# A change to a kernel

A Trainium2 kernel in Tile for eight cores. Each change is traced through the code before it is run; then its result is given, and at the end why.

## The inputs

From the reference program:

~~~python
kernel_name = 'mk_conv_seq_d1_conv_nhwc512_91566b'
~~~

The reference program's inputs, by name, type and shape, before any split over the cores:

~~~text
x: bfloat16 [8, 30, 30, 512]
L0_conv_w_q: bfloat16 [512, 512]
L0_conv_b_q: bfloat16 [512]
L0_conv_w_k: bfloat16 [512, 512]
L0_conv_b_k: bfloat16 [512]
L0_conv_w_v: bfloat16 [512, 512]
L0_conv_b_v: bfloat16 [512]
L0_conv_w_o: bfloat16 [512, 512]
L0_conv_b_o: bfloat16 [512]
L0_conv_dist_bias: bfloat16 [60, 8]
L0_conv_dir_bias: bfloat16 [16, 8]
L0_conv_ln1_g: bfloat16 [512]
L0_conv_ln1_b: bfloat16 [512]
L0_conv_w1: bfloat16 [512, 2048]
L0_conv_b1: bfloat16 [2048]
L0_conv_w2: bfloat16 [2048, 512]
L0_conv_b2: bfloat16 [512]
L0_conv_ln2_g: bfloat16 [512]
L0_conv_ln2_b: bfloat16 [512]
~~~

## The kernel

This version passes the check below. Lines that stand in the diff are not repeated here, as marked.

~~~python
import numpy as np
import ml_dtypes
# ... lines 3 to 8 stand in the diff
ALU = mybir.AluOpType
AX = mybir.AxisListType
G = 30
S = G * G
D = 512
NH = 8
DK = 64
FF = 2048
EPS = 1e-5
KT = 120
NKT = 8
SP = KT * NKT
BL = 450
OFF = (0, 128, 256, 322)
# ... lines 23 to 37 stand in the diff
    ri = (ang / (2.0 * np.pi) * 16.0).astype(np.int64) % 16
    ri = np.where((dh == 0) & (dw == 0), 0, ri)
    ok = (np.abs(dh) < G) & (np.abs(dw) < G)
    oh = np.zeros((76, TR, PITCH), np.float32)
    for i in range(TR):
        for j in range(PITCH):
            if ok[i, j]:
                oh[di[i, j], i, j] = 1.0
                oh[60 + ri[i, j], i, j] = 1.0
# ... lines 47 to 317 stand in the diff
~~~

## The check

Each version is built for the chip and then run in the instruction-level simulator with its race detector on. The run must end, and the outputs must be finite and agree with the reference within bounds. A version can fail by a data race, a semaphore race, a deadlock, NaN or inf, wrong values, a read of memory that it has not written, or a refusal by the build. The simulator fills memory that was never written with NaN and refuses most reads of bytes that still belong to an earlier tile. Tile gives a tile its slot at its first write; tiles of one tag take their slots in the order in which the code first writes them, while other ready work may be reordered; a deadlock over slots is found when the kernel is built.

## Change 1, to the kernel above

~~~diff
--- before.py
+++ after.py
@@ -3,6 +3,7 @@
 import concourse.bass as bass
 import concourse.tile as tile
 from concourse import mybir
+from concourse.replica_groups import get_cc_xor_peer_info
 BF = mybir.dt.bfloat16
 F32 = mybir.dt.float32
 AF = mybir.ActivationFunctionType
@@ -23,15 +24,18 @@
 PITCH = 60
 TR = 62
 TN = TR * PITCH
-MR = 43
-ML = MR * PITCH
+ML = 43 * PITCH
+MLQ = 58 * PITCH
+BIAS_MAX = 8.0
+INV_MIN, INV_MAX = 4e-31, 1.1e26
+GOOD = 2 * 128 * 64 + 2 * 76 * NH
 def input_shard_spec():
     return {"x": (("core_a", "core_b", "hbm"), None, None, None)}
-def _one_hot_bias_table():
+def _one_hot_bias_table(sign):
     a = np.arange(TR)[:, None]
     b = np.arange(PITCH)[None, :]
-    dh = a - 29 + 0 * b
-    dw = b - 29 + 0 * a
+    dh = sign * (a - 29) + 0 * b
+    dw = sign * (b - 29) + 0 * a
     dist = np.sqrt(dh.astype(np.float64) ** 2 + dw.astype(np.float64) ** 2)
     di = np.minimum(dist.astype(np.int64), 59)
     ang = np.arctan2(dh.astype(np.float64), dw.astype(np.float64)) + np.pi
@@ -47,271 +51,420 @@
     return oh.reshape(76, TN).astype(ml_dtypes.bfloat16)
 def kernel(tc, ins, outs):
     nc = tc.nc
-    x = ins["x"].rearrange("b h w d -> (b h w) d")
-    out = outs[0].rearrange("b h w d -> b (h w) d")
-    W = {k[len("L0_conv_"):]: v for k, v in ins.items() if k != "x"}
-    onehot_d = nc.inline_tensor(_one_hot_bias_table(), "bias_onehot")
-    ident_d = nc.inline_tensor(np.eye(128, dtype=np.float32).astype(ml_dtypes.bfloat16), "ident128")
-    tab_d = nc.dram_tensor("bias_exp_table", [NH, TN], BF)
-    land_d = nc.dram_tensor("landing", [8, 8, 128, D], BF)
-    def bcast(v, n):
-        h = v[:]
-        return bass.AP(h.tensor, h.offset, [[0, n], [1, D]])
-    def colvec(v, n):
-        return v[:].rearrange("(n p) -> p n", p=128)
     with (
         tc.sbuf_pool(name="const", bufs=1) as cp,
         tc.sbuf_pool(name="big", bufs=1) as bp,
         tc.sbuf_pool(name="lap", bufs=1) as lp,
-        tc.sbuf_pool(name="mbuf", bufs=2) as mp,
-        tc.sbuf_pool(name="pbuf", bufs=3) as pp,
+        tc.sbuf_pool(name="lap2", bufs=1) as l2,
         tc.sbuf_pool(name="work", bufs=2) as wp,
         tc.sbuf_pool(name="small", bufs=4) as sp,
         tc.psum_pool(name="psS", bufs=2) as psS,
         tc.psum_pool(name="psC", bufs=2) as psC,
         tc.psum_pool(name="psM", bufs=2) as psM,
+        tc.manual_schedule(engines={mybir.EngineType.PE, mybir.EngineType.SP}),
     ):
-        ident = cp.tile([128, 128], BF, name="ident")
-        nc.sync.dma_start(ident[:], ident_d[:])
-        xs = lp.tile([KT, NKT, D], BF, name="xs", offset=0)
-        for t in range(0, 6, 2):
-            nc.sync.dma_start(xs[:, t:t + 2, :], x[t * KT:(t + 2) * KT, :].rearrange("(t p) d -> p t d", p=KT))
-        nc.sync.dma_start(xs[:, 6, :], x[6 * KT:7 * KT, :])
-        nc.sync.dma_start(xs[0:60, 7, :], x[7 * KT:S, :])
-        wq = lp.tile([128, 4, D], BF, name="wq", offset=24576)
-        wk = lp.tile([128, 4, D], BF, name="wk", offset=28672)
-        wv = lp.tile([128, 4, D], BF, name="wv", offset=32768)
-        wo = bp.tile([128, 4, D], BF, name="wo")
-        for t_, n_ in ((wq, "w_q"), (wk, "w_k")):
-            nc.scalar.dma_start(t_[:], W[n_][:, :].rearrange("(k p) n -> p k n", p=128))
-        tabs = cp.tile([76, NH], BF, name="tabs")
-        nc.scalar.dma_start(tabs[0:60, :], W["dist_bias"][:, :])
-        nc.scalar.dma_start(tabs[60:76, :], W["dir_bias"][:, :])
-        oh = lp.tile([76, TN], BF, name="oh", offset=8192)
-        nc.scalar.dma_start(oh[:], onehot_d[:])
-        nc.scalar.dma_start(wv[:], W["w_v"][:, :].rearrange("(k p) n -> p k n", p=128))
-        def vec128(name, n):
-            raw = cp.tile([128, n], BF, name=name + "_r")
-            nc.gpsimd.dma_start(raw[:], colvec(W[name], n))
-            v = cp.tile([128, n], F32, name=name + "_c")
-            nc.gpsimd.tensor_copy(v[:], raw[:])
-            return v
-        def row128(name):
-            v = cp.tile([128, D], BF, name=name + "_b")
-            nc.gpsimd.dma_start(v[:], bcast(W[name], 128))
-            return v
-        bq = vec128("b_q", 4)
-        bk = vec128("b_k", 4)
-        bv = row128("b_v")
-        bqs = cp.tile([128, 4], F32, name="bqs")
-        nc.gpsimd.tensor_scalar_mul(bqs[:], bq[:], 0.125)
-        KE = bp.tile([128, NH, SP], BF, name="KE")
-        nc.gpsimd.memset(KE[:], 0.0)
-        VA = bp.tile([KT, NKT, NH, DK + 1], BF, name="VA")
-        nc.vector.memset(VA[:, 7, :, :], 0.0)
-        nc.vector.memset(VA[:, 0:7, :, DK:DK + 1], 1.0)
-        nc.vector.memset(VA[0:60, 7, :, DK:DK + 1], 1.0)
-        bo = row128("b_o")
-        g1 = vec128("ln1_g", 4)
-        b1l = vec128("ln1_b", 4)
-        bf1 = vec128("b1", 16)
-        g1r, b1r, b2r = row128("ln1_g"), row128("ln1_b"), row128("b2")
-        g2r, b2l = row128("ln2_g"), row128("ln2_b")
-        b12 = cp.tile([128, D], BF, name="b12")
-        nc.gpsimd.tensor_tensor(b12[:], b1r[:], b2r[:], ALU.add)
-        epsm = cp.tile([128, 1], F32, name="epsm")
-        nc.gpsimd.memset(epsm[:], -0.5)
-        ones = cp.tile([KT, KT], F32, name="ones")
-        nc.vector.memset(ones[:], -1.0 / KT)
-        xr = bp.tile([128, 8, D], BF, name="xr")
-        xT = lp.tile([128, 4, S], BF, name="xT", offset=36864)
+        _body(tc, nc, ins, outs, cp, bp, lp, l2, wp, sp, psS, psC, psM)
+def _body(tc, nc, ins, outs, cp, bp, lp, l2, wp, sp, psS, psC, psM):
+    x = ins["x"].rearrange("b h w d -> (b h w) d")
+    out = outs[0].rearrange("b h w d -> b (h w) d")
+    W = {k[len("L0_conv_"):]: v for k, v in ins.items() if k != "x"}
+    onehot_d = nc.inline_tensor(_one_hot_bias_table(1), "bias_onehot")
+    onehot_q_d = nc.inline_tensor(_one_hot_bias_table(-1), "bias_onehot_by_query")
+    ident_d = nc.inline_tensor(np.eye(128, dtype=np.float32).astype(ml_dtypes.bfloat16), "ident128")
+    tab_d = nc.dram_tensor("bias_exp_table", [NH, TN], BF)
+    tabq_d = nc.dram_tensor("bias_table_by_query", [NH, TN], F32)
+    ctx_d = nc.dram_tensor("ctx_rows", [S, D], BF)
+    ident = cp.tile([128, 128], BF, name="ident")
+    nc.scalar.dma_start(ident[:], ident_d[:])
+    xs = lp.tile([KT, NKT, D], BF, name="xs", offset=0)
+    for t in range(0, 6, 2):
+        nc.sync.dma_start(xs[:, t:t + 2, :], x[t * KT:(t + 2) * KT, :].rearrange("(t p) d -> p t d", p=KT))
+    nc.sync.dma_start(xs[:, 6, :], x[6 * KT:7 * KT, :])
+    nc.sync.dma_start(xs[0:60, 7, :], x[7 * KT:S, :])
+    def weight(pool, name, n, **kw):
+        w = pool.tile([128, W[name].shape[0] // 128, n], BF, name="t_" + name, **kw)
+        return w, W[name][:, :].rearrange("(k p) n -> p k n", p=128)
+    wq, wq_d = weight(lp, "w_q", D, offset=24576)
+    wk, wk_d = weight(lp, "w_k", D, offset=28672)
+    wv, wv_d = weight(lp, "w_v", D, offset=32768)
+    wo, wo_d = weight(bp, "w_o", D)
+    w1, w1_d = weight(bp, "w1", FF)
+    oh = lp.tile([76, TN], BF, name="oh", offset=8192)
+    nc.scalar.dma_start(wq[:], wq_d)
+    tabs = cp.tile([76, NH], BF, name="tabs")
+    nc.scalar.dma_start(tabs[0:60, :], W["dist_bias"][:, :])
+    nc.scalar.dma_start(tabs[60:76, :], W["dir_bias"][:, :])
+    nc.scalar.dma_start(wk[:], wk_d)
+    nc.sync.dma_start(oh[:], onehot_d[:])
+    nc.sync.dma_start(wv[:], wv_d)
+    def colvec(v):
+        return v[:].rearrange("(n p) -> p n", p=128)
+    def vec128(name, n, eng):
+        raw = cp.tile([128, n], BF, name=name + "_r")
+        eng.dma_start(raw[:], colvec(W[name]))
+        v = cp.tile([128, n], F32, name=name + "_c")
+        nc.gpsimd.tensor_copy(v[:], raw[:])
+        return v
+    def row128(name, eng):
+        v = cp.tile([128, D], BF, name=name + "_b")
+        h = W[name][:]
+        eng.dma_start(v[:], bass.AP(h.tensor, h.offset, [[0, 128], [1, D]]))
+        return v
+    bq = vec128("b_q", 4, nc.gpsimd)
+    bk = vec128("b_k", 4, nc.gpsimd)
+    bv = row128("b_v", nc.gpsimd)
+    bqs = cp.tile([128, 4], F32, name="bqs")
+    nc.gpsimd.tensor_scalar_mul(bqs[:], bq[:], 0.125)
+    KE = l2.tile([128, NH, SP], BF, name="KE", offset=0)
+    Q = l2.tile([128, 4, S], BF, name="Q", offset=15360)
+    VA = l2.tile([KT, NKT, NH, DK + 1], BF, name="VA", offset=22560)
+    for p in range(4):
+        nc.vector.memset(KE[64:128, 2 * p, :], 0.0)
+        nc.vector.memset(KE[0:64, 2 * p + 1, :], 0.0)
+        nc.vector.memset(KE[0:64, 2 * p, S:SP], 0.0)
+        nc.vector.memset(KE[64:128, 2 * p + 1, S:SP], 0.0)
+    nc.gpsimd.memset(VA[:, 7, :, :], 0.0)
+    nc.gpsimd.memset(VA[:, 0:7, :, DK:DK + 1], 1.0)
+    nc.gpsimd.memset(VA[0:60, 7, :, DK:DK + 1], 1.0)
+    powm = cp.tile([128, 1], F32, name="powm")
+    nc.gpsimd.memset(powm[:], -0.5)
+    ones = cp.tile([KT, KT], F32, name="ones")
+    nc.vector.memset(ones[:], -1.0 / KT)
+    xT = lp.tile([128, 4, S], BF, name="xT", offset=36864)
+    for t in range(NKT):
+        n = KT if t < 7 else 60
+        ps = psM.tile([128, 4, 128], BF, name="ps_t", tag="mm")
+        for k in range(4):
+            nc.tensor.transpose(ps[:, k, 0:n], xs[0:n, t, k * 128:(k + 1) * 128], ident[0:n, 0:n])
+        dst, src = xT[:, :, t * KT:t * KT + n], ps[:, :, 0:n]
+        if t % 2 == 0:
+            nc.vector.tensor_copy(dst, src)
+        else:
+            nc.scalar.activation(dst, src, AF.Copy)
+    nshift = cp.tile([KT, NH], F32, name="nshift")
+    def proj_q(p, b):
+        c = slice(b * BL, (b + 1) * BL)
+        ps = psM.tile([128, 512], F32, name="ps_q", tag="mm")
+        for k in range(4):
+            nc.tensor.matmul(ps[:, 0:BL], wq[:, k, p * 128:(p + 1) * 128], xT[:, k, c], start=(k == 0), stop=(k == 3))
+        if p == 0:
+            nc.scalar.activation(Q[:, p, c], ps[:, 0:BL], AF.Identity, bias=bqs[:, p:p + 1], scale=0.125)
+        else:
+            nc.vector.tensor_scalar(Q[:, p, c], ps[:, 0:BL], 0.125, bqs[:, p:p + 1], ALU.mult, ALU.add)
+    def proj_k(p, b):
+        c = slice(b * BL, (b + 1) * BL)
+        ps = psM.tile([128, 512], F32, name="ps_k", tag="mm")
+        for k in range(4):
+            nc.tensor.matmul(ps[:, 0:BL], wk[:, k, p * 128:(p + 1) * 128], xT[:, k, c], start=(k == 0), stop=(k == 3))
+        nc.vector.tensor_scalar_add(KE[0:64, 2 * p, c], ps[0:64, 0:BL], bk[0:64, p:p + 1])
+        if p == 0:
+            nc.scalar.activation(KE[64:128, 2 * p + 1, c], ps[64:128, 0:BL], AF.Identity, bias=bk[64:128, p:p + 1])
+        else:
+            nc.vector.tensor_scalar_add(KE[64:128, 2 * p + 1, c], ps[64:128, 0:BL], bk[64:128, p:p + 1])
+    top = {}
+    def shift_max(p):
+        top[p] = sp.tile([KT, 2], F32, name="cs", tag="cs")
+        ps = psM.tile([128, 2, 128], F32, name="ps_e", tag="mm")
+        for e in range(2):
+            nc.tensor.matmul(ps[0:KT, e, :], KE[:, 2 * p + e, KT:2 * KT], Q[:, p, 0:128], start=True, stop=True)
+        nc.vector.tensor_reduce(top[p][:], ps[0:KT, :, :], AX.X, ALU.max)
+    def shift_mean(p):
+        ps = psM.tile([128, 512], F32, name="ps_c", tag="mm")
+        nc.tensor.matmul(ps[0:KT, 0:2], ones[:], top[p][:], start=True, stop=True)
+        nc.vector.tensor_copy(nshift[:, 2 * p:2 * p + 2], ps[0:KT, 0:2])
+    def v_tile(t):
+        n = KT if t < 7 else 60
+        ps = psM.tile([128, 512], F32, name="ps_v", tag="mm")
+        for k in range(4):
+            nc.tensor.matmul(ps[0:n, :], xT[:, k, t * KT:t * KT + n], wv[:, k, :], start=(k == 0), stop=(k == 3))
+        nc.vector.tensor_tensor(VA[0:n, t, :, 0:DK], ps[0:n, :].rearrange("p (h d) -> p h d", h=NH),
+                                bv[0:n, :].rearrange("p (h d) -> p h d", h=NH), ALU.add)
+    te = lp.tile([NH, TN], BF, name="te", offset=16384)
+    def bias_table(c):
+        ps = psS.tile([128, 2, 512], F32, name="ps_b", tag="s")
+        for s in range(2):
+            o = (2 * c + s) * 465
+            nc.tensor.matmul(ps[0:NH, s, 0:465], tabs[:], oh[:, o:o + 465], start=True, stop=True)
+        nc.scalar.activation(te[:, 2 * c * 465:(2 * c + 2) * 465].rearrange("h (s n) -> h s n", s=2),
+                             ps[0:NH, :, 0:465], AF.Exp)
+    proj_q(0, 0)
+    proj_k(0, 0)
+    for c in range(4):
+        bias_table(c)
+    nc.sync.dma_start(tab_d[:], te[:])
+    shift_max(0)
+    proj_q(0, 1)
+    proj_k(0, 1)
+    shift_mean(0)
+    th = tab_d[:]
+    def bias_tile(h, b):
+        m = l2.tile([KT, ML], BF, name="M", tag="M", offset=30880, bufs=4)
+        first = 15 * PITCH * (1 - b)
+        nc.sync.dma_start(m[:], bass.AP(th.tensor, th.offset + h * TN + first, [[PITCH, 4], [1, G], [1, ML]]))
+        return m
+    RL = cp.tile([128, 16, 4], F32, name="RL")
+    def part(b, h, u, P, m):
+        ps = psS.tile([128, 2, 512], F32, name="ps_s", tag="s")
+        for s in range(2):
+            t = 2 * u + s
+            nc.tensor.matmul(ps[0:KT, s, 0:BL], KE[:, h, t * KT:(t + 1) * KT], Q[:, h // 2, b * BL:(b + 1) * BL],
+                             start=True, stop=True)
+        pv = P[:, 2 * u:2 * u + 2, :]
+        nc.scalar.activation(pv, ps[0:KT, :, 0:BL], AF.Exp, bias=nshift[:, h:h + 1])
+        o0 = (8 * u + 14) * PITCH + 29
+        mv = bass.AP(m.tensor, m.offset + o0, [list(m.ap[0]), [4 * PITCH, 2], [-PITCH, 15], [-1, G]])
+        p4 = pv.rearrange("p s (a c) -> p s a c", c=G)
+        nc.vector.tensor_tensor(p4, p4, mv, ALU.mult)
+    ctx = bp.tile([128, 8, D], BF, name="ctx")
+    pend = []
+    def drain_one():
+        C, b, h, P, i = pend.pop(0)
+        if C[0] is None:
+            C[0] = psC.tile([128, 4, DK + 1], F32, name="C", tag="c")
+        o = OFF[i]
+        c = C[0]
         for t in range(NKT):
-            n = KT if t < 7 else 60
-            ps = psM.tile([128, 4, 128], BF, name="ps_t", tag="mm")
+            nc.tensor.matmul(c[:, i, :], P[:, t, o:o + 128], VA[:, t, h, :], start=(t == 0), stop=(t == NKT - 1))
+        if i == 3:
+            r = RL[:, b * 8 + h, :]
+            nc.vector.reciprocal(r, c[:, :, DK])
+            rb = bass.AP(r.tensor, r.offset, [list(r.ap[0]), list(r.ap[1]), [0, DK]])
+            nc.vector.tensor_tensor(ctx[:, 4 * b:4 * b + 4, h * DK:(h + 1) * DK], c[:, :, 0:DK], rb, ALU.mult)
+    def layer_norm_stats(y):
+        st = sp.tile([128, 6], F32, name="st", tag="st")
+        nc.vector.bn_stats(st[:], y)
+        mv = sp.tile([128, 2], F32, name="mv", tag="mv")
+        nc.vector.bn_aggr(mv[:], st[:])
+        rs = sp.tile([128, 1], F32, name="rs", tag="rs")
+        nc.gpsimd.tensor_scalar_add(rs[:], mv[:, 1:2], EPS)
+        nc.gpsimd.tensor_tensor(rs[:], rs[:], powm[:], ALU.pow)
+        return mv, rs
+    z1 = bp.tile([128, 8, D], BF, name="z1")
+    res = bp.tile([128, 8, D], BF, name="res")
+    aT = bp.tile([128, 4, S], BF, name="aT")
+    xr = bp.tile([128, 8, D], BF, name="xr")
+    cTs = {}
+    def oproj_t(j, eng=None):
+        ps = psM.tile([128, 4, 128], BF, name="ps_ct", tag="mm")
+        for k in range(4):
+            nc.tensor.transpose(ps[:, k, :], ctx[:, j, k * 128:(k + 1) * 128], ident[:])
+        cTs[j] = wp.tile([128, 4, 128], BF, name="cT", tag="cT")
+        if eng is nc.vector:
+            nc.vector.tensor_copy(cTs[j][:], ps[:])
+        else:
+            nc.scalar.activation(cTs[j][:], ps[:], AF.Copy)
+    def oproj_m(j):
+        cT = cTs.pop(j)
+        ps = psM.tile([128, 512], F32, name="ps_o", tag="mm")
+        for k in range(4):
+            nc.tensor.matmul(ps[:], cT[:, k, :], wo[:, k, :], start=(k == 0), stop=(k == 3))
+        y = wp.tile([128, D], F32, name="y", tag="y")
+        nc.vector.tensor_tensor(y[:], ps[:], xr[:, j, :], ALU.add)
+        mv, rs = layer_norm_stats(y[:])
+        nc.vector.tensor_scalar(z1[:, j, :], y[:], mv[:, 0:1], rs[:], ALU.subtract, ALU.mult)
+    def residual(b):
+        for j in range(4 * b, 4 * b + 4):
+            nc.gpsimd.tensor_tensor(res[:, j, :], z1[:, j, :], vecs["g1r"][:], ALU.mult)
+            nc.gpsimd.tensor_tensor(res[:, j, :], res[:, j, :], vecs["b12"][:], ALU.add)
+    def to_features(b):
+        for k in range(4):
+            ps = psC.tile([128, 512], BF, name="ps_at", tag="c")
+            for i, o in enumerate(OFF):
+                nc.tensor.transpose(ps[:, o:o + 128], z1[:, 4 * b + i, k * 128:(k + 1) * 128], ident[:])
+            nc.vector.tensor_scalar(aT[:, k, b * BL:(b + 1) * BL], ps[:, 0:BL], vecs["g1"][:, k:k + 1],
+                                    vecs["b1l"][:, k:k + 1], ALU.mult, ALU.add)
+    def ffn1(b, hT, f):
+        ps = psS.tile([128, 2, 512], F32, name="ps_h", tag="s")
+        for e in range(2):
             for k in range(4):
-                nc.tensor.transpose(ps[:, k, 0:n], xs[0:n, t, k * 128:(k + 1) * 128], ident[0:n, 0:n])
-            dst, src = xT[:, :, t * KT:t * KT + n], ps[:, :, 0:n]
-            if t % 2 == 0:
-                nc.vector.tensor_copy(dst, src)
-            else:
-                nc.scalar.activation(dst, src, AF.Copy)
-        Q = bp.tile([128, 4, S], BF, name="Q")
-        def proj_qk(p):
-            ps = psS.tile([128, 2, 512], F32, name="ps_q", tag="s")
-            for b in range(2):
-                for k in range(4):
-                    nc.tensor.matmul(ps[:, b, 0:BL], wq[:, k, p * 128:(p + 1) * 128], xT[:, k, b * BL:(b + 1) * BL],
-                                     start=(k == 0), stop=(k == 3))
-            nc.scalar.activation(Q[:, p, :].rearrange("q (b n) -> q b n", b=2), ps[:, :, 0:BL], AF.Identity,
-                                 bias=bqs[:, p:p + 1], scale=0.125)
-            ps = psS.tile([128, 2, 512], F32, name="ps_k", tag="s")
-            for b in range(2):
-                for k in range(4):
-                    nc.tensor.matmul(ps[:, b, 0:BL], wk[:, k, p * 128:(p + 1) * 128], xT[:, k, b * BL:(b + 1) * BL],
-                                     start=(k == 0), stop=(k == 3))
-            nc.vector.tensor_scalar_add(KE[0:64, 2 * p, 0:S].rearrange("q (b n) -> q b n", b=2), ps[0:64, :, 0:BL], bk[0:64, p:p + 1])
-            nc.scalar.activation(KE[64:128, 2 * p + 1, 0:S].rearrange("q (b n) -> q b n", b=2), ps[64:128, :, 0:BL], AF.Identity,
-                                 bias=bk[64:128, p:p + 1])
-        def bias_table():
-            te = lp.tile([NH, TN], BF, name="te", offset=16384)
-            for c in range(4):
-                ps = psS.tile([128, 2, 512], F32, name="ps_b", tag="s")
+                nc.tensor.matmul(ps[:, e, 0:BL], w1[:, k, (f + e) * 128:(f + e + 1) * 128], aT[:, k, b * BL:(b + 1) * BL],
+                                 start=(k == 0), stop=(k == 3))
+            nc.scalar.activation(hT[:, f + e, :], ps[:, e, 0:BL], AF.Gelu, bias=vecs["bf1"][:, f + e:f + e + 1])
+    def ffn2(hT, j):
+        o = OFF[j % 4]
+        ps = psM.tile([128, 512], F32, name="ps_f", tag="mm")
+        for f in range(16):
+            nc.tensor.matmul(ps[:], hT[:, f, o:o + 128], w2[:, f, :], start=(f == 0), stop=(f == 15))
+        y = wp.tile([128, D], F32, name="y2", tag="y")
+        nc.vector.tensor_tensor(y[:], ps[:], res[:, j, :], ALU.add)
+        mv, rs = layer_norm_stats(y[:])
+        z = wp.tile([128, D], BF, name="z2", tag="z2")
+        nc.vector.tensor_scalar(z[:], y[:], mv[:, 0:1], rs[:], ALU.subtract, ALU.mult)
+        nc.vector.tensor_tensor(z[:], z[:], vecs["g2r"][:], ALU.mult)
+        fin = wp.tile([128, D], BF, name="fin", tag="fin", bufs=4)
+        nc.vector.tensor_tensor(fin[:], z[:], vecs["b2l"][:], ALU.add)
+        return fin
+    vecs = {}
+    def load_vecs():
+        for k_, n in (("bo", "b_o"), ("g1r", "ln1_g"), ("b1r", "ln1_b"), ("b2", "b2"), ("g2r", "ln2_g"), ("b2l", "ln2_b")):
+            vecs[k_] = row128(n, nc.sync)
+        vecs["g1"] = vec128("ln1_g", 4, nc.sync)
+        vecs["b1l"] = vec128("ln1_b", 4, nc.sync)
+        vecs["bf1"] = vec128("b1", 16, nc.sync)
+        vecs["b12"] = cp.tile([128, D], BF, name="b12")
+        nc.gpsimd.tensor_tensor(vecs["b12"][:], vecs["b1r"][:], vecs["b2"][:], ALU.add)
+    def load_xr(b):
+        for i, o in enumerate(OFF):
+            j = 4 * b + i
+            nc.sync.dma_start(xr[:, j, :], x[b * BL + o:b * BL + o + 128, :])
+            nc.gpsimd.tensor_tensor(xr[:, j, :], xr[:, j, :], vecs["bo"][:], ALU.add)
+    units = [(0, 0), (1, 0), (0, 1), (1, 1)] + [(h, 0) for h in range(2, 8)] + [(h, 1) for h in range(2, 8)]
+    fill = {}
+    def at(n, f, *a):
+        fill.setdefault(n, []).append((f, a))
+    for t in range(8):
+        at(t // 2, v_tile, t)
+    for p, ns in ((1, (4, 5, 7, 9, 10, 11)), (2, (13, 15, 17, 19, 20, 21)), (3, (22, 24, 26, 28, 29, 30))):
+        for n, (f, a) in zip(ns, ((proj_q, (p, 0)), (proj_k, (p, 0)), (proj_q, (p, 1)), (proj_k, (p, 1)),
+                                  (shift_max, (p,)), (shift_mean, (p,)))):
+            at(n, f, *a)
+    for i in range(4):
+        at(46 + 3 * i, oproj_t, i)
+        at(47 + 3 * i, oproj_m, i)
+    w2 = None
+    Ms = {}
+    for n in range(4):
+        Ms[n] = bias_tile(*units[n])
+    load_vecs()
+    nc.sync.dma_start(wo[:], wo_d)
+    nc.sync.dma_start(w1[:], w1_d)
+    for n, (h, b) in enumerate(units):
+        if n not in Ms:
+            Ms[n] = bias_tile(h, b)
+        if n == 6:
+            load_xr(0)
+        if n == 10:
+            w2, w2_d = weight(lp, "w2", D, offset=24576)
+            nc.sync.dma_start(w2[:], w2_d)
+            load_xr(1)
+        P = l2.tile([KT, NKT, BL], BF, name="P", tag="P", offset=51776, bufs=3)
+        C = [None]
+        for u in range(4):
+            part(b, h, u, P, Ms[n][:])
+            if pend:
+                drain_one()
+            for f, a in fill.pop(4 * n + u, ()):
+                f(*a)
+        pend.extend((C, b, h, P, i) for i in range(4))
+    to_features(0)
+    while pend:
+        drain_one()
+    good = cp.tile([128, 4], F32, name="good")
+    nc.gpsimd.memset(good[:], 0.0)
+    junk = cp.tile([128, 64], BF, name="junk")
+    one1 = cp.tile([128, 1], F32, name="one1")
+    nc.gpsimd.memset(one1[:], 1.0)
+    for c, (v, lim, op) in enumerate(((tabs[:], -BIAS_MAX, ALU.is_ge), (tabs[:], BIAS_MAX, ALU.is_le),
+                                      (RL[:].rearrange("p a b -> p (a b)"), INV_MIN, ALU.is_ge),
+                                      (RL[:].rearrange("p a b -> p (a b)"), INV_MAX, ALU.is_le))):
+        np_, nf = v.shape
+        nc.vector.tensor_scalar(junk[0:np_, 0:nf], v, lim, None, op, ALU.add, accum_out=good[0:np_, c:c + 1])
+    def exact_attention():
+        ohq = lp.tile([76, TN], BF, name="ohq", offset=14432)
+        nc.sync.dma_start(ohq[:], onehot_q_d[:])
+        tq = l2.tile([NH, TN], F32, name="tq", offset=51776)
+        for c in range(4):
+            ps = psS.tile([128, 2, 512], F32, name="ps_bq", tag="s")
+            for s in range(2):
+                o = (2 * c + s) * 465
+                nc.tensor.matmul(ps[0:NH, s, 0:465], tabs[:], ohq[:, o:o + 465], start=True, stop=True)
+            nc.vector.tensor_copy(tq[:, 2 * c * 465:(2 * c + 2) * 465].rearrange("h (s n) -> h s n", s=2),
+                                  ps[0:NH, :, 0:465])
+        nc.sync.dma_start(tabq_d[:], tq[:])
+        tqh = tabq_d[:]
+        mq = l2.tile([KT, MLQ], F32, name="mq", offset=30880)
+        sc = l2.tile([KT, S], F32, name="sc", offset=44800)
+        pr = l2.tile([KT, S], BF, name="pr", offset=48416)
+        pT = l2.tile([KT, NKT, KT], BF, name="pT", offset=66688)
+        cf = l2.tile([KT, NKT, DK], BF, name="cf", offset=68640)
+        for h in range(NH):
+            nc.sync.dma_start(mq[:], bass.AP(tqh.tensor, tqh.offset + h * TN, [[PITCH, 4], [1, G], [1, MLQ]]))
+            for t in range(NKT):
+                n = KT if t < 7 else 60
+                q = slice(t * KT, t * KT + n)
+                ps = psS.tile([128, 2, 512], F32, name="ps_x", tag="s")
                 for s in range(2):
-                    o = (2 * c + s) * 465
-                    nc.tensor.matmul(ps[0:NH, s, 0:465], tabs[:], oh[:, o:o + 465], start=True, stop=True)
-                nc.scalar.activation(te[:, 2 * c * 465:(2 * c + 2) * 465].rearrange("h (s n) -> h s n", s=2),
-                                     ps[0:NH, :, 0:465], AF.Exp)
-            nc.sync.dma_start(tab_d[:], te[:])
-        bias_table()
-        th = tab_d[:]
-        def bias_tile(b, p):
-            m = mp.tile([KT, 2, ML], BF, name="M", tag="M")
-            for e in range(2):
-                src = bass.AP(th.tensor, th.offset + (2 * p + e) * TN + (15 - 15 * b) * PITCH,
-                              [[PITCH, 4], [1, G], [1, ML]])
-                nc.sync.dma_start(m[:, e, :], src)
-            return m
-        for p in range(4):
-            proj_qk(p)
+                    nc.tensor.matmul(ps[0:n, s, 0:BL], Q[:, h // 2, q], KE[:, h, s * BL:(s + 1) * BL], start=True, stop=True)
+                m = mq[0:n, :]
+                for s in range(2):
+                    o0 = (29 + 4 * t - 15 * s) * PITCH + 29
+                    mv = bass.AP(m.tensor, m.offset + o0, [list(m.ap[0]), [-PITCH, 15], [-1, G]])
+                    nc.vector.tensor_tensor(sc[0:n, s * BL:(s + 1) * BL].rearrange("p (a c) -> p a c", c=G),
+                                            ps[0:n, s, 0:BL].rearrange("p (a c) -> p a c", c=G), mv, ALU.add)
+                nm = sp.tile([KT, 1], F32, name="nm", tag="nm")
+                nc.vector.tensor_reduce(nm[0:n], sc[0:n, :], AX.X, ALU.max, negate=True)
+                nc.scalar.activation(pr[0:n, :], sc[0:n, :], AF.Exp, bias=nm[0:n])
+                pt = psM.tile([128, NKT, 128], BF, name="ps_p", tag="mm")
+                for c in range(NKT):
+                    w = KT if c < 7 else 60
+                    nc.tensor.transpose(pt[0:w, c, 0:n], pr[0:n, c * KT:c * KT + w], ident[0:n, 0:n])
+                nc.vector.tensor_copy(pT[:, 0:7, 0:n], pt[0:KT, 0:7, 0:n])
+                nc.vector.tensor_copy(pT[0:60, 7, 0:n], pt[0:60, 7, 0:n])
+                av = psC.tile([128, DK + 1], F32, name="ps_av", tag="c")
+                for c in range(NKT):
+                    w = KT if c < 7 else 60
+                    nc.tensor.matmul(av[0:n, :], pT[0:w, c, 0:n], VA[0:w, c, h, :], start=(c == 0), stop=(c == NKT - 1))
+                rl = sp.tile([KT, 1], F32, name="rlx", tag="rlx")
+                nc.vector.reciprocal(rl[0:n], av[0:n, DK:DK + 1])
+                nc.vector.tensor_scalar(cf[0:n, t, :], av[0:n, 0:DK], rl[0:n], None, ALU.mult)
+            hc = slice(h * DK, (h + 1) * DK)
+            nc.sync.dma_start(ctx_d[0:7 * KT, hc].rearrange("(t p) d -> p t d", p=KT), cf[:, 0:7, :])
+            nc.sync.dma_start(ctx_d[7 * KT:S, hc], cf[0:60, 7, :])
         for b in range(2):
             for i, o in enumerate(OFF):
-                nc.gpsimd.dma_start(xr[:, 4 * b + i, :], x[b * BL + o:b * BL + o + 128, :])
-        nc.scalar.dma_start(wo[:], W["w_o"][:, :].rearrange("(k p) n -> p k n", p=128))
-        w1 = bp.tile([128, 4, FF], BF, name="w1")
-        nc.scalar.dma_start(w1[:], W["w1"][:, :].rearrange("(k p) n -> p k n", p=128))
-        for j in range(8):
-            nc.gpsimd.tensor_tensor(xr[:, j, :], xr[:, j, :], bo[:], ALU.add)
-        cs = cp.tile([KT, NH], F32, name="cs")
-        for hh in range(0, NH, 4):
-            ps = psS.tile([128, 2, 512], F32, name="ps_e", tag="s")
-            pv = ps[:].rearrange("p a (c n) -> p (a c) n", n=128)
-            for h in range(hh, hh + 4):
-                nc.tensor.matmul(pv[0:KT, h - hh, :], KE[:, h, 3 * KT:4 * KT], Q[:, h // 2, 0:128], start=True, stop=True)
-            nc.vector.tensor_reduce(cs[:, hh:hh + 4], pv[0:KT, 0:4, :], AX.X, ALU.max)
-        ps = psM.tile([128, 512], F32, name="ps_c", tag="mm")
-        nc.tensor.matmul(ps[0:KT, 0:NH], ones[:], cs[:], start=True, stop=True)
-        nshift = cp.tile([KT, NH], F32, name="nshift")
-        nc.vector.tensor_copy(nshift[:], ps[0:KT, 0:NH])
-        for t in range(NKT):
-            n = KT if t < 7 else 60
-            ps = psM.tile([128, 512], F32, name="ps_v", tag="mm")
-            for k in range(4):
-                nc.tensor.matmul(ps[0:n, :], xT[:, k, t * KT:t * KT + n], wv[:, k, :], start=(k == 0), stop=(k == 3))
-            nc.vector.tensor_tensor(VA[0:n, t, :, 0:DK], ps[0:n, :].rearrange("p (h d) -> p h d", h=NH),
-                                    bv[0:n, :].rearrange("p (h d) -> p h d", h=NH), ALU.add)
-        w2 = lp.tile([128, 16, D], BF, name="w2", offset=24576)
-        nc.sync.dma_start(w2[:], W["w2"][:, :].rearrange("(k p) n -> p k n", p=128))
-        mt = [None]
-        RL = cp.tile([128, 16, 4], F32, name="RL")
-        def scores(b, h):
-            P = pp.tile([KT, NKT, BL], BF, name="P", tag="P")
-            if h % 2 == 0:
-                mt[0] = bias_tile(b, h // 2)
-            m = mt[0][:, h % 2, :]
-            for u in range(4):
-                ps = psS.tile([128, 2, 512], F32, name="ps_s", tag="s")
-                for s in range(2):
-                    t = 2 * u + s
-                    nc.tensor.matmul(ps[0:KT, s, 0:BL], KE[:, h, t * KT:(t + 1) * KT], Q[:, h // 2, b * BL:(b + 1) * BL],
-                                     start=True, stop=True)
-                pv = P[:, 2 * u:2 * u + 2, :]
-                nc.scalar.activation(pv, ps[0:KT, :, 0:BL], AF.Exp, bias=nshift[:, h:h + 1])
-                o0 = (4 * 2 * u + 14) * PITCH + 29
-                mv = bass.AP(m.tensor, m.offset + o0, [list(m.ap[0]), [4 * PITCH, 2], [-PITCH, 15], [-1, G]])
-                p4 = pv.rearrange("p s (a c) -> p s a c", c=G)
-                nc.vector.tensor_tensor(p4, p4, mv, ALU.mult)
-            return P
-        def av(b, h, P, ctx):
-            C = psC.tile([128, 4, DK + 1], F32, name="C", tag="c")
-            for i, o in enumerate(OFF):
-                for q in range(NKT):
-                    t = q
-                    nc.tensor.matmul(C[:, i, :], P[:, q, o:o + 128], VA[:, t, h, :], start=(q == 0), stop=(q == NKT - 1))
-            r = RL[:, b * 8 + h, :]
-            nc.vector.reciprocal(r, C[:, :, DK])
-            rb = bass.AP(r.tensor, r.offset, [list(r.ap[0]), list(r.ap[1]), [0, DK]])
-            nc.vector.tensor_tensor(ctx[:, :, h * DK:(h + 1) * DK], C[:, :, 0:DK], rb, ALU.mult)
-        def layer_norm_stats(y):
-            st = sp.tile([128, 6], F32, name="st", tag="st")
-            nc.vector.bn_stats(st[:], y)
-            mv = sp.tile([128, 2], F32, name="mv", tag="mv")
-            nc.vector.bn_aggr(mv[:], st[:])
-            rs = sp.tile([128, 1], F32, name="rs", tag="rs")
-            nc.gpsimd.tensor_scalar_add(rs[:], mv[:, 1:2], EPS)
-            nc.gpsimd.tensor_tensor(rs[:], rs[:], epsm[:], ALU.pow)
-            return mv, rs
-        def oproj(b, ctx, aT, res):
-            cT = wp.tile([128, 4, 4, 128], BF, name="cT", tag="cT", bufs=1)
-            for i in range(4):
-                ps = psM.tile([128, 4, 128], BF, name="ps_ct", tag="mm")
-                for k in range(4):
-                    nc.tensor.transpose(ps[:, k, :], ctx[:, i, k * 128:(k + 1) * 128], ident[:])
-                nc.vector.tensor_copy(cT[:, :, i, :], ps[:])
-            z = wp.tile([128, 4, D], BF, name="z", tag="z", bufs=1)
-            for i in range(4):
-                ps = psM.tile([128, 512], F32, name="ps_o", tag="mm")
-                for k in range(4):
-                    nc.tensor.matmul(ps[:], cT[:, k, i, :], wo[:, k, :], start=(k == 0), stop=(k == 3))
-                y = wp.tile([128, D], F32, name="y", tag="y")
-                nc.vector.tensor_tensor(y[:], ps[:], xr[:, 4 * b + i, :], ALU.add)
-                mv, rs = layer_norm_stats(y[:])
-                nc.vector.tensor_scalar(z[:, i, :], y[:], mv[:, 0:1], rs[:], ALU.subtract, ALU.mult)
-                nc.gpsimd.tensor_tensor(res[:, i, :], z[:, i, :], g1r[:], ALU.mult)
-                nc.gpsimd.tensor_tensor(res[:, i, :], res[:, i, :], b12[:], ALU.add)
-            for k in range(4):
-                ps = psM.tile([128, 512], BF, name="ps_at", tag="mm")
-                for i, o in enumerate(OFF):
-                    nc.tensor.transpose(ps[:, o:o + 128], z[:, i, k * 128:(k + 1) * 128], ident[:])
-                nc.vector.tensor_scalar(aT[:, k, :], ps[:, 0:BL], g1[:, k:k + 1], b1l[:, k:k + 1], ALU.mult, ALU.add)
-        def ffn1(aT, hT, fs):
-            for f in fs:
-                ps = psM.tile([128, 512], F32, name="ps_h", tag="mm")
-                for k in range(4):
-                    nc.tensor.matmul(ps[:, 0:BL], w1[:, k, f * 128:(f + 1) * 128], aT[:, k, :], start=(k == 0), stop=(k == 3))
-                nc.scalar.activation(hT[:, f, :], ps[:, 0:BL], AF.Gelu, bias=bf1[:, f:f + 1])
-        def ffn2(hT, res, i):
-            o = OFF[i]
-            ps = psM.tile([128, 512], F32, name="ps_f", tag="mm")
-            for f in range(16):
-                nc.tensor.matmul(ps[:], hT[:, f, o:o + 128], w2[:, f, :], start=(f == 0), stop=(f == 15))
-            y = wp.tile([128, D], F32, name="y2", tag="y")
-            nc.vector.tensor_tensor(y[:], ps[:], res[:, i, :], ALU.add)
-            mv, rs = layer_norm_stats(y[:])
-            z = wp.tile([128, D], BF, name="z2", tag="z2")
-            nc.vector.tensor_scalar(z[:], y[:], mv[:, 0:1], rs[:], ALU.subtract, ALU.mult)
-            nc.vector.tensor_tensor(z[:], z[:], g2r[:], ALU.mult)
-            fin = wp.tile([128, D], BF, name="fin", tag="fin", bufs=3)
-            nc.vector.tensor_tensor(fin[:], z[:], b2l[:], ALU.add)
-            return fin
-        with tc.collective(replica_groups=[list(range(8))], shared_outs=[land_d[:]], sems=8) as cc:
-            def send(b, i, fin):
-                j = 4 * b + i
-                dst = land_d[j].rearrange("r p d -> p r d")
-                inc = cc.remote_dma_broadcast_einops(dst, fin[:], remote_sem=cc.sems[j], repeat="R p d -> S p R d")
-                cc.wait_inc(cc.sems[j], inc, acquire=[dst])
-                lo = 0 if i < 3 else 62
-                r0 = b * BL + OFF[i]
-                nc.sync.dma_start(out[:, r0 + lo:r0 + 128, :], land_d[j, :, lo:128, :])
-            ctxs = [bp.tile([128, 4, D], BF, name="ctx%d" % b) for b in range(2)]
-            aTs = [bp.tile([128, 4, BL], BF, name="aT%d" % b) for b in range(2)]
-            ress = [bp.tile([128, 4, D], BF, name="res%d" % b) for b in range(2)]
-            hT = lp.tile([128, 16, BL], BF, name="hT", offset=0)
-            prev = None
-            for b in range(2):
-                for h in range(NH):
-                    P = scores(b, h)
-                    if prev is not None:
-                        av(*prev)
-                        if prev[0] == 0 and prev[1] == NH - 1:
-                            oproj(0, ctxs[0], aTs[0], ress[0])
-                        if prev[0] == 1 and prev[1] % 2 == 0:
-                            ffn1(aTs[0], hT, range(prev[1] * 2, prev[1] * 2 + 4))
-                    prev = (b, h, P, ctxs[b])
-            av(*prev)
-            for i in range(4):
-                send(0, i, ffn2(hT, ress[0], i))
-            oproj(1, ctxs[1], aTs[1], ress[1])
-            hT2 = lp.tile([128, 16, BL], BF, name="hT2", offset=0)
-            ffn1(aTs[1], hT2, range(16))
-            for i in range(4):
-                send(1, i, ffn2(hT2, ress[1], i))
+                nc.sync.dma_start(ctx[:, 4 * b + i, :], ctx_d[b * BL + o:b * BL + o + 128, :])
+    h0 = lp.tile([128, 16, BL], BF, name="hT0", offset=0)
+    ffn1(0, h0, 0)
+    ps = psM.tile([128, 512], F32, name="ps_g", tag="mm")
+    nc.tensor.matmul(ps[0:1, 0:4], one1[:], good[:], start=True, stop=True)
+    cnt = cp.tile([1, 1], F32, name="cnt")
+    nc.vector.tensor_reduce(cnt[:], ps[0:1, 0:4], AX.X, ALU.add)
+    cnti = cp.tile([1, 1], mybir.dt.int32, name="cnti")
+    nc.vector.tensor_copy(cnti[:], cnt[:])
+    ffn1(0, h0, 2)
+    ET = mybir.EngineType
+    safe = nc.values_load(cnti[0:1, 0:1], engines=[ET.PE, ET.Activation, ET.DVE, ET.SP, ET.Pool])
+    ffn1(0, h0, 4)
+    with tc.If(safe < GOOD, preferred_fallthrough_block=False):
+        exact_attention()
+        for j in range(4):
+            oproj_t(j)
+            oproj_m(j)
+        to_features(0)
+        for f in (0, 2, 4):
+            ffn1(0, h0, f)
+    land = l2.tile([128, 8, 7, D], BF, name="land", offset=0)
+    h1 = l2.tile([128, 16, BL], BF, name="hT1", offset=57344)
+    with tc.collective(replica_groups=[list(range(8))], shared_outs=[land[:]], sems=8) as cc:
+        def send(j, fin):
+            lo = 62 if j % 4 == 3 else 0
+            r0 = (j // 4) * BL + OFF[j % 4]
+            nc.scalar.dma_start(out[0, r0 + lo:r0 + 128, :], fin[lo:128, :])
+            total = sum(bin(get_cc_xor_peer_info(r, r).peer_dma_mask).count("1") for r in range(1, 8))
+            for arm in tc.SwitchCoreId([ET.Pool, ET.SP], n=128):
+                rank = arm.logical % 8
+                if rank:
+                    to = get_cc_xor_peer_info(arm.logical, rank, node_id_4=arm.node_id_4)
+                    cc.remote_dma(land[lo:128, j, rank - 1, :], fin[lo:128, :], remote_sem=cc.sems[j], pid=to.peer_pid,
+                                  routing_id=to.peer_routing_id, dma_engine_mask=to.peer_dma_mask)
+                else:
+                    cc.wait_entry_barrier(synchronizes=[land[:]])
+                    cc.wait_inc(cc.sems[j], total, acquire=[land[:, j, :, :]])
+                    nc.sync.dma_start(out[1:8, r0 + lo:r0 + 128, :].rearrange("r p d -> p r d"), land[lo:128, j, :, :])
+        oproj_t(4)
+        for j in range(4, 8):
+            ffn1(0, h0, 6 + 2 * (j - 4))
+            oproj_m(j)
+            if j < 7:
+                oproj_t(j + 1)
+        residual(0)
+        ffn1(0, h0, 14)
+        send(0, ffn2(h0, 0))
+        to_features(1)
+        residual(1)
+        for i in range(1, 4):
+            send(i, ffn2(h0, i))
+        for f in range(0, 16, 2):
+            ffn1(1, h1, f)
+        for i in range(4):
+            send(4 + i, ffn2(h1, 4 + i))
~~~

### Trace

1. Hunks in order.
   - Import of `get_cc_xor_peer_info`.
   - Constants `ML`, `MLQ`, `BIAS_MAX`, `INV_MIN/MAX`, `GOOD`; a sign argument for the one-hot table.
   - Pools: `mbuf` and `pbuf` go, `lap2` (offset-placed) comes; PE and SP become manually scheduled.
   - Projections split per half; `KE`, `Q`, `VA`, `M`, `P` move to fixed offsets.
   - Shift taken from key tile 1; units reordered; AV drained in quarters through `pend`.
   - A guard count and `tc.If` fallback.
   - `land` moves from DRAM to SBUF; the broadcast becomes remote sends to rank 0 under `SwitchCoreId`.

2. `lap2` bytes per partition. `KE` 8·960·2 = 15360, ends 15360. `Q` 7200, ends 22560. `VA` 8·8·65·2 = 8320, ends 30880. `M` 5160, padded to 5184, ·4 = 20736, ends 51616. `P` 51776 + 3·7200 = 73376. Fallback: `mq` 30880–44800, `sc` to 48400, `pr` 48416–50216, `tq` 51776–66656, `pT` 66688–68608, `cf` 68640–69664. Nothing simultaneously live overlaps. `land` is 8·7·512·2 = 57344 from 0; `h1` is 57344–71744. They abut.

3. `lap`: `w2` 24576–40960 lies over `wq`, `wk`, `wv` and part of `xT`. Is it loaded too early? It is first written at n = 10 (part 40); the last projection is at part 28 and the last `v_tile` at part 3. Their reads precede it in code, so the slot release orders it. `hT0` 0–14400 covers `xs` and `oh`, both finished. `ohq` 14432–21872 covers the tail of `oh` and `te`, also finished.

4. SBUF total: `big` is 4096 + 16384 + 4·8192 + 7200 = 60448; `lap` 44064; `lap2` 73376; `work` 2048 + 4096 + 2048 + 4096 = 12288. That is 190176, plus about 11 KiB of constants and small tiles: near 201 KB, against about 208 KiB (212992). There is more than 5 KiB of room. PSUM: 2·2 + 2 + 2 = 8 banks; `ps_p` is 8·128·2 = 2048 bytes, one bank.

5. Does any zero half of `KE` go missing without the full memset? Even heads zero 64:128 everywhere and 0:64 in S:SP; odd heads mirror it; `proj_k` fills the other 0:900. All bytes are written. `VA[:, 7]` is zeroed, then ones and `v_tile` fill rows 0:60. Padded keys therefore have zero V and zero ones column.

6. Order of first uses. `shift_max(0)` reads `KE[..., 120:240]` and `Q[..., 0:128]`, both inside block 0, already projected. Pair 1 shift ends at 11 and unit 4 starts at part 16; pair 2 ends at 21, unit 6 starts at 24; pair 3 ends at 30, unit 8 starts at 32. Units (0,1) and (1,1) use pair 0, whose second blocks precede the loop. `v_tile(7)` is at part 3; the first drain is in unit 1, part 4. All writers come first.

7. Bias slices: u = 0 minimum (14·60 + 29) − 840 − 29 = 0; u = 3, s = 1 maximum 2309 + 240 = 2549 < 2580. DRAM end 900 + 180 + 29 + 2580 = 3689 ≤ 3720. Fallback maximum (29 + 28)·60 + 29 = 3449 < 3480. In bounds, and the main-path formula is the former one.

8. Could program order on PE deadlock on `psC`? Each unit drains exactly the four quarters of the previous unit, and `C` is first written in its first drain. After unit 15, four undrained entries remain with `C[0]` None, so `to_features(0)` takes slots whose readers wait only on DVE. `z1[0:4]` is written by `oproj_m` at parts 47 to 56; its `ctx` for b = 0 ends in unit 10, parts 40 to 43. No cycle. `cT` has two buffers and at most two are live.

9. SP order: the `tab_d` store waits for `te`, then come four M loads, vectors, `wo`, `w1`. `M` of unit 4 waits for unit 0's multiplies, which need none of the later SP loads. `load_xr(0)` at n = 6 precedes `oproj_m(0)` at part 47. SP can advance.

10. PSUM accumulation: the four groups of `C` share a bank but run one after another, `start=(t == 0)`; a later clear leaves finished data, and nothing returns to an earlier region. The Trainium skill says that only bits are cleared, not data. The same holds for `ps_e` and for `pt` transposes. Overlapping columns 322:384 in `ps_at` are rewritten with the same tokens' values.

11. Guard: `good` is zeroed, then 76·8 twice and 128·64 twice give 1216 + 16384 = 17600 = `GOOD`. The fp32 matmul sums small integers exactly. If a test fails, the fallback recomputes `ctx`, `z1`, `aT` and `h0` blocks 0 to 5, exactly those issued before the `If`. Both arms leave consistent state; `oproj` for j ≥ 4 runs afterwards.

12. FFN coverage: f = 0, 2, 4 before, 6 to 12 in the loop, then 14: all sixteen before `ffn2(h0, 0)`. `residual(0)` precedes it and `residual(1)` follows `oproj_m(7)`. `h1` gets f = 0 to 14 in pairs. `fin` has four slots, released by its DMA readers.

13. Collective. Rank r sends `fin` to `land[lo:128, j, r-1, :]` on core 0; rank 0 waits on `cc.sems[j]` for the sum of the seven masks' set bits and writes `out[1:8]`, while `out[0]` comes from its own `fin`. Each j has its own semaphore and all seven increments are required, so no partial set meets the wait. For j = 3 and 7 only rows 62:128 are sent and only those are read.

14. Can a remote write land on core 0 while `KE` or `P` is live? `land` is a `shared_outs` tile over those slots, and rank 0 names it in `cc.wait_entry_barrier(synchronizes=[land[:]])`; readiness follows the old tiles' release. The senders show no explicit barrier, so their ordering rests on `cc.remote_dma`, whose body is not printed. The Trainium skill does not say.

15. Is the mask bit count the real increment? The same function supplies both `dma_engine_mask` and `total`, so they agree by construction for cores 0 to 7.

16. Other cores write only `out[0]`; `out[1:8]` stays unwritten there. Whether each core's copy is compared is not printed. The input names a shard per core, while the output is the whole batch, assembled on rank 0. This is the main open point, and it would show as NaN if every copy counted.

17. Weighing: no certain fault on the printed lines. The riskiest new access is the remote write into `land` over retired `KE`/`VA`/`P` bytes, closed by `shared_outs=[land[:]]` with the entry barrier and by `cc.wait_inc(cc.sems[j], total, acquire=[land[:, j, :, :]])`. The forecast is a pass, with rank-0-only assembly as the residual risk.

Verdict before the run: it passes the check (chance of passing: 66 in 100).

### Result

The version passed the check.

## Why change 1 passed

A near version read memory that it had not written, or went out of bounds:

~~~text
concourse.bass_interp.WorkerFailure: Worker process crashed during simulation: 1 (exit code 1), 2 (exit code 1), 3 (exit code 1), 4 (exit code 1), 5 (exit code 1), 6 (exit code 1), 7 (exit code 1), 8 (exit code 1)
Worker 1 raised RuntimeError: Attempt to read data for sbuf tensor nshift_231 (id: 27) accessed memory that's uninitialized
(The other workers' errors are in this exception's `raised`, and on stderr.)
~~~

From that version to this one:

~~~diff
--- before.py
+++ after.py
@@ -315,5 +315,5 @@
     for t in range(8):
         at(t // 2, v_tile, t)
-    for p, ns in ((1, (4, 6, 8, 10, 12, 13)), (2, (14, 16, 18, 20, 22, 23)), (3, (24, 26, 28, 30, 32, 33))):
+    for p, ns in ((1, (4, 5, 7, 9, 10, 11)), (2, (13, 15, 17, 19, 20, 21)), (3, (22, 24, 26, 28, 29, 30))):
         for n, (f, a) in zip(ns, ((proj_q, (p, 0)), (proj_k, (p, 0)), (proj_q, (p, 1)), (proj_k, (p, 1)),
                                   (shift_max, (p,)), (shift_mean, (p,)))):
~~~

The narrowest place is the order in which `nshift` is filled. `part` reads it as `bias=nshift[:, h:h + 1]` in the `Exp`, and pair p's two columns are written only by `shift_mean(p)`, which for pairs 1 to 3 runs as filler after the `part` call of the same number; pair 0's call stands before the loop.

Heads 6 and 7 are `units[8]` and `units[9]`, so their first `part` calls are numbers 32 and 36. In the near version pair 3 had `(24, 26, 28, 30, 32, 33)`: `shift_mean(3)` came after part 33, while part 32 had already read column 6. The message names `nshift_231` as read uninitialized, which fits; it does not name the column. Pairs 1 and 2 were in time there: 13 before 16 and 23 before 24.

This version's `(22, 24, 26, 28, 29, 30)` puts `shift_mean(3)` after part 30, before 32. Its second projections, at 26 and 28, also precede unit 8, whose parts 32 to 35 read all of `KE` for head 6. Pairs 1 and 2 end at 11 and 21.

The rule comes from the message and the code: a read traced ahead of its writer gets no dependency on it, so the column is still unwritten.

On a chip. No chip run of this version is shown, and a pass in the simulator leaves that open.

The trace in hindsight. Step 6 decided it: its numbers 11/16, 21/24 and 30/32 recount correctly, and it places the projections of pair 0 into `KE` and `Q` before their reads too.

The count in step 8, "its `ctx` for b = 0 ends in unit 10, parts 40 to 43", holds: the last b = 0 unit is `units[9]`, drained in unit 10, which is parts 40 to 43. Steps 2, 7 and 11 also recount. 

Steps 14 and 16 rested on unseen lines: the sender-side ordering inside `cc.remote_dma`, and which cores' outputs are compared. The pass settles both for this checker. In step 13, `cc.wait_inc` holds no engine; rank 0's output DMA waits because it reads `land[:, j, :, :]`, named in `acquire=`.

To carry over. When setup work is scheduled as numbered filler between main-loop calls, compare each writer's slot with the first call that reads its result, counting whether filler runs before or after the call of the same number.
